# A change to a kernel

A Trainium2 kernel in raw Bass. Each change is traced through the code before it is run; then its result is given, and at the end why.

## The inputs

The reference program's inputs, by name, type and shape:

~~~text
x: float32 [32, 128, 1024]
ctx_4096: float32 [32, 128, 1024]
L0_xattn_Wq: float32 [128, 128]
L0_xattn_bq: float32 [128]
L0_xattn_Wk: float32 [128, 128]
L0_xattn_bk: float32 [128]
L0_xattn_Wv: float32 [128, 128]
L0_xattn_bv: float32 [128]
L0_xattn_Wo: float32 [128, 128]
L0_xattn_bo: float32 [128]
L0_xattn_gn_w: float32 [128]
L0_xattn_gn_b: float32 [128]
L1_xattn_Wq: float32 [1024, 1024]
L1_xattn_Aq: float32 [1024, 16]
L1_xattn_Bq: float32 [16, 1024]
L1_xattn_Wk: float32 [1024, 256]
L1_xattn_Ak: float32 [1024, 16]
L1_xattn_Bk: float32 [16, 256]
L1_xattn_Wv: float32 [1024, 256]
L1_xattn_Av: float32 [1024, 16]
L1_xattn_Bv: float32 [16, 256]
L1_xattn_Wo: float32 [1024, 1024]
L1_xattn_Ao: float32 [1024, 16]
L1_xattn_Bo: float32 [16, 1024]
~~~

## The kernel

This version passes the check below. Parts that the changes do not touch are left out, as marked.

~~~python
from contextlib import ExitStack
import concourse.bass as bass
from concourse import mybir
F32 = mybir.dt.float32
F32R = mybir.dt.float32r
BF16 = mybir.dt.bfloat16
ALU = mybir.AluOpType
ACT = mybir.ActivationFunctionType
AX_X = mybir.AxisListType.X
P = 128
BANK = 512
DMA = 16
def xattn_two_layers(nc, x, ctx_4096, Wq0, bq0, Wk0, bk0, Wv0, bv0, Wo0, bo0, gn_w, gn_b,
# ... lines 14 to 39 left out
    with ExitStack() as ctx:
# ... lines 41 to 78 left out
        lora_cols = {"kv": 2 * KV, "q": HID, "o": HID}
        lora_aT = {m: sb(f"lora_aT_{m}", [P, HID], F32R) for m in ("kv", "o")}
        lora_b = {m: sb(f"lora_b_{m}", [P, lora_cols[m]], F32R) for m in ("kv", "o")}
        lora_a, lora_a3, lora_b3 = {}, {}, {}
        def lora_raw(m):
            lora_a[m] = sb(f"lora_a_{m}", [P, NC, 2 * R])
            lora_a3[m] = sb(f"lora_a3_{m}", [P, NC, P])
            lora_b3[m] = sb(f"lora_b3_{m}", [P, lora_cols[m]])
# ... lines 87 to 102 left out
        att = sb("att", [P, P])
# ... lines 104 to 114 left out
        lora_b["q"] = sb("lora_b_q", [P, HID], F32R)
# ... lines 116 to 119 left out
        for m in ("kv", "q"):
# ... lines 121 to 177 left out
        S = {n: ctx.enter_context(nc.semaphore(n)) for n in (
            "const", "y_in0", "y_in1", "x_in0", "x_in1", "w_raw0", "w_raw1", "w0_in", "bias_in", "cols_in", "lora_in_kv", "lora_in_q", "lora_in_o",
            "wkv_in0", "wkv_in1", "lora_stack_kv", "lora_stack_q", "lora_stack_o", "lora_b_hi", "lora_b_lo", "lora_turn", "lora_hi", "lora_aT",
# ... lines 181 to 184 left out
            "s_mm", "s_sb", "s_max", "s_neg", "s_exp", "s_rec", "att", "n1_mm", "n1", "mix_mm",
            "mix", "mix_hi", "mix_lo", "xbias", "x_hi", "x_lo", "mx_mm", "bn", "agg", "st",
            "st1_mm", "dev", "nm", "st2", "st2_mm", "ve", "pow", "gsc", "gbi", "h", "kv_mm",
            "kv", "kv_keys", "kT_mm", "kT_hi", "kT", "h_out0", "h_out1", "kv_out0", "kv_out1", "stack_ones",
# ... lines 189 to 197 left out
        units = [("kv", c, 0) for c in range(NC)]
# ... lines 199 to 219 left out
        def prep_parts(n):
            m, c, half = units[n]
            raw = raw_piece(n)
            if m == "kv":
# ... lines 224 to 229 left out
        factors = {"kv": ((Ak, 0, Bk, 0), (Av, R, Bv, KV)), "q": ((Aq, 0, Bq, 0),), "o": ((Ao, 0, Bo, 0),)}
        LORA_IN = {"kv": 8 * DMA, "q": 4 * DMA, "o": 11 * DMA}
        LORA_AT = {"kv": 0, "q": 2, "o": 4}
        small_uses = [(("lora", m, h), "lora_aT", LORA_AT[m] + h + 1) for m in ("kv",) for h in range(2)]
# ... lines 234 to 378 left out
        def score_column(k):
            return k % (GB * GB * NQ)
        def log_columns(chunk):
            first = LOG_GROUPS[chunk][0] % GB * GB * NQ
            return slice(first, first + GB * NQ * len(LOG_GROUPS[chunk]))
        def hT_tile(i):
            b, half = divmod(i, 2)
            return [hT[(b // GB + 1) % 2][:, b % GB // 2, part, GROUP * half:GROUP * (half + 1), b % 2 * P:(b % 2 + 1) * P]
                    for part in range(2)]
        def turned(i):
            return bank(turn_bank(i)).rearrange("p (c n) -> p c n", c=GROUP)
        def op_part(m, part):
            return op[m][:, part, :, :].rearrange("p j n -> p (j n)")
        def yT_half(b, half, part):
            return yT[b % 2][:, 4 * half:4 * half + 4, part, :]
        def tensor_program(pe):
            def small_bank(*key):
                if key in small_freed:
                    name, count = small_freed[key]
                    pe.wait_ge(S[name], count)
                return small[key]
            def turn_y(b):
                if b >= B:
                    return
                pe.wait_ge(S[f"y_in{b % 2}"], DMA * (b // 2 + 1))
                if b:
                    pe.wait_ge(S["yT_lo"], 2 * b)
                else:
                    pe.wait_ge(S["const"], CONST["ident"])
                for c in range(NC):
                    m = pe.transpose(banks[0][:, c * P:(c + 1) * P], y_in[b % 2][:, c * P:(c + 1) * P], ident[:])
                    if c % 4 == 3:
                        m.then_inc(S["yT_mm"], 1)
            def stack_lora(m, half):
                pe.wait_ge(S[f"lora_stack_{m}"], 3)
                if m != "kv" and half == 1:
                    pe.wait_ge(S["lora_aT"], LORA_AT[m] + 1)
                ps = small_bank("lora", m, half)
                for c in range(4):
                    t = pe.transpose(ps[:, c * P:(c + 1) * P], lora_a3[m][:, 4 * half + c, :], ident[:])
                t.then_inc(S["lora_turn"], 1)
            def prep_product(n):
# ... lines 421 to 427 stand in the diff
                pe.matmul(ps, lora_aT[m][:, c * P:(c + 1) * P], lora_b[m][:, half * BANK:(half + 1) * BANK],
                          start=True, stop=True).then_inc(S["prep_mm"], 1)
            def turn_layer0():
                pe.wait_ge(S["w0_in"], 3 * DMA)
                for i in range(3):
                    m = pe.transpose(bank(4)[:, i * P:(i + 1) * P], w0_raw[:, i, :], ident[:])
                m.then_inc(S["w0_turn"], 1)
            def spread_biases():
                pe.wait_ge(S["bias_in"], 3 * DMA)
                pe.wait_ge(S["const"], CONST["ones"])
                for i in range(2):
                    m = pe.matmul(bank(5)[:, i * P:(i + 1) * P], ones_row[:], bias_rows[:, i, :], start=True, stop=True)
                m.then_inc(S["bias_spread"], 1)
            def gram_products(b):
                if b:
                    pe.wait_ge(S["gram_m"], b)
                    pe.wait_ge(S["gram_h"], b)
                if units_of(b - 1)[:-1]:
                    pe.wait_ge(S["prep_merged"], units_of(b - 1)[0] + 1)
                if b - 1 in STACKED:
                    pe.wait_ge(S["lora_aT"], LORA_AT[STACKED[b - 1]] + 2)
                for c in range(NC):
                    if c % 4 == 0:
                        pe.wait_ge(S["yT_lo"], 2 * b + c // 4 + 1)
                    m = pe.matmul(bank(3)[:, 0:2 * P], yT[b % 2][:, c, 0, :], yT[b % 2][:, c, :, :],
                                  start=c == 0, stop=c == NC - 1)
                m.then_inc(S["gram_mm"], 1)
            def kv_products(b, chunks):
                for c in chunks:
                    if c == 0 and b:
                        pe.wait_ge(S["kv"], b)
                    if b == 0:
                        pe.wait_ge(S["yT_lo"], c // 4 + 1)
                        pe.wait_ge(S["wkv_lo_dve" if c % 2 else "wkv_lo_pool"], c // 2 + 1)
                    for part, w in ((0, wkv_hi), (0, wkv_lo), (1, wkv_hi)):
                        first = c == 0 and part == 0 and w is wkv_hi
                        m = pe.matmul(bank(2), yT[b % 2][:, c, part, :], w[:, c, :], start=first,
                                      stop=c == NC - 1 and part == 1)
                    if c == NC - 1:
                        m.then_inc(S["kv_mm"], 1)
            def turn_gram(b):
                ps = small_bank("gram", b)
# ... lines 470 to 493 left out
            def n1_product(b):
                ps = small_bank("n1", b)
                pe.wait_ge(S["att"], b + 1)
                pe.matmul(ps[:, 0:P], att[:], woT0, start=True, stop=True).then_inc(S["n1_mm"], 1)
# ... lines 498 to 521 left out
            def turn_h(i):
# ... lines 523 to 530 left out
                else:
                    pe.wait_ge(S["kv"], B)
# ... lines 533 to 642 left out
                if n % 2 == 0:
                    pe.wait_ge(S[f"again_in{n // 2 % 4}"], 2 * DMA * (n // 8 + 1))
                if g == 0:
                    pe.wait_ge(S[f"rows_in{k % 2}"], 3 * DMA * (k // 2 + 1))
                pe.matmul(again_bank(n), k_stack[STACK_ROWS, 2 + k % 2, g, :],
                          again_stack(k)[STACK_ROWS, g, :, :].rearrange("p j n -> p (j n)"),
                          start=True, stop=True).then_inc(S["st_mm"], 1)
            def context(k, w):
                pe.wait_ge(S[f"v_in{k % 2}"], DMA * (k // 2 + 1))
                if k:
                    pe.wait_ge(S["c"], k)
                pe.wait_ge(S["lse_lo"], sum(slot + LOG_ROWS <= w for slot in log_slot.values()))
                pe.wait_ge(S["st_exp"], GQ * (k + 1))
                for g in range(GQ):
                    m = pe.matmul(bank(3)[g * HD:(g + 1) * HD, :], v_in[:, k % 2, g, :],
                                  probT[:, (GQ * k + g) % PROBS, :], start=True, stop=True)
                m.then_inc(S["pv_mm"], 1)
            def keep_on(n):
                for _ in range(n):
                    pe.transpose(bank(3)[:, 3 * P:4 * P], ident[:], ident[:])
            pe.wait_ge(S["const"], CONST["ident"])
            keep_on(14)
            turn_y(0)
            keep_on(4)
            for half in range(2):
                stack_lora("kv", half)
            spread_biases()
            keep_on(6)
            prep_product(0)
            prep_product(1)
            gram_products(0)
            turn_layer0()
            prep_product(2)
            turn_gram(0)
            prep_product(3)
            t1_product(0)
            kv_products(0, (0,))
            prep_product(4)
            score_product(0)
            kv_products(0, (1, 2))
            prep_product(5)
            n1_product(0)
# ... lines 685 to 695 stand in the diff
                kv_products(b, (0,))
                turn_gram(b)
                kv_products(b, (1,))
                mean_product(b - 1)
                t1_product(b)
                if b in STACKED:
                    stack_lora(STACKED[b], 0)
                kv_products(b, (2,))
                var_product(b - 1)
                score_product(b)
                turn_y(b + 1)
                for n in units_of(b)[:-1]:
                    prep_product(n)
                kv_products(b, (3, 4))
                if last:
                    turn_h(0)
                kv_products(b, (5,))
                if b in STACKED:
                    stack_lora(STACKED[b], 1)
                n1_product(b)
                if last:
                    turn_h(1)
                kv_products(b, (6,))
                mix_product(b)
                if last:
                    turn_h(2)
                kv_products(b, (7,))
                turn_k(b - 1)
                for n in units_of(b)[-1:]:
                    prep_product(n)
                if last:
                    turn_h(3)
                mixed_x(b)
            turn_k(B - 1)
            for w in range(END):
                if w in score_at:
                    scores(score_at[w])
                if w < 4:
                    turn_h(turn_at[w])
                if w < 8:
                    project_first(w)
                elif w < QUERY_SLOTS:
# ... lines 738 to 755 left out
        def scalar_program(act):
            def stack_lora(m, half):
                act.wait_ge(S["lora_turn"], LORA_AT[m] + half + 1)
                act.copy(lora_aT[m][:, half * BANK:(half + 1) * BANK], small["lora", m, half]).then_inc(S["lora_hi"], 1)
            def round_factor(m):
                act.wait_ge(S[f"lora_in_{m}"], LORA_IN[m])
                act.copy(lora_b[m][:], lora_b3[m][:]).then_inc(S["lora_b_hi"], 1)
            def round_yT(b, half):
# ... lines 764 to 769 left out
                act.copy(yT_half(b, half, 0), bank(half).rearrange("p (c n) -> p c n", c=4)).then_inc(S["yT_hi"], 1)
            def prep_round(n):
# ... lines 772 to 778 left out
                act.copy(hi, raw).then_inc(S["prep_hi"], 1)
            def out_hi(m, half):
# ... lines 781 to 787 left out
                act.copy(wo[m][0][:, of, :], wo_raw[m][:, of, :]).then_inc(S["wo_hi"], 1)
            def begin_gram(b):
# ... lines 790 to 793 left out
                act.copy(gram_mixed[:], bank(3)[:, P:2 * P]).then_inc(S["gram_m"], 1)
            def turn_layer0():
                act.wait_ge(S["w0_turn"], 1)
                act.copy(w0T[:].rearrange("p a b -> p (a b)"), bank(4)[:, 0:3 * P]).then_inc(S["w0T"], 1)
            def keep_biases():
                act.wait_ge(S["bias_spread"], 1)
                act.copy(bqk[:].rearrange("p a b -> p (a b)"), bank(5)[:, 0:2 * P]).then_inc(S["bqk"], 1)
            def split_x(b):
# ... lines 802 to 804 left out
                act.copy(x_hi[:], x_in[b % 2][:]).then_inc(S["x_hi"], 1)
            def sum_y(b):
# ... lines 807 to 811 left out
                act.activation(lora_aT["kv"][:] if b else x_hi[:], y_in[b % 2][:], ACT.Copy,
# ... lines 813 to 818 left out
            def round_mix(b):
                act.wait_ge(S["mix"], b + 1)
                act.copy(mix_split[:, 0, :], mix[:]).then_inc(S["mix_hi"], 1)
            def softmax0(b):
                act.wait_ge(S["s_neg"], b + 1)
                act.activation(att[:], att[:], ACT.Exp, bias=att_stat[:, 1:2], scale=1.0,
                               accum_out=att_stat[:, 2:3]).then_inc(S["s_exp"], 1)
            def evacuate_n1(b):
# ... lines 827 to 829 left out
                act.copy(n1[:], small["n1", b][:, 0:P]).then_inc(S["n1"], 1)
# ... lines 831 to 835 left out
            def evacuate_kv(b):
# ... lines 837 to 839 left out
                act.copy(kv_sb[b % 2][:, 0:KV].rearrange("p (q d g) -> p q d g", q=NQ, d=HD),
                         bank(2)[:, 0:KV].rearrange("p (q g d) -> p q d g", q=NQ, g=GQ)).then_inc(S["kv_keys"], 1)
                act.copy(kv_sb[b % 2][:, KV:2 * KV], bank(2)[:, KV:2 * KV]).then_inc(S["kv"], 1)
            def evacuate_kT(b):
# ... lines 844 to 846 left out
                act.copy(kT_sb[b % 2][:, :, 0, :], small["kT", b][:, 0:KV].rearrange("p (q t) -> p q t", q=NQ)).then_inc(S["kT_hi"], 1)
            def round_hT(i):
                for name in ("gram_mm", "kv_mm", "ysum", "x_hi", "x_lo"):
                    act.wait_ge(S[name], B - 1 if i < 4 else B)
                act.wait_ge(S["yT_mm"], 2 * (B - 1) if i < 4 else 2 * B)
                act.wait_ge(S["hT_mm"], i + 1)
                act.copy(hT_tile(i)[0], turned(i)).then_inc(S["hT_hi"], 1)
            def exponents(n):
                k, g = score_half(n), n % GQ
                if n == 0:
                    act.wait_ge(S["prep_mm"], N_UNITS)
                if n == GB * GB * NQ * GQ:
                    act.wait_ge(S["lse"], 1)
                act.wait_ge(S["neg"], n + 1)
                for j in range(GROUP):
                    part = score_bank(n)[:, j * P:(j + 1) * P]
                    act.activation(part, part, ACT.Exp, bias=negs[:, n % RING, j:j + 1], scale=SCORE1,
                                   accum_out=sums[:, score_column(k), g, j:j + 1]).then_inc(S["exp"], 1)
            def logarithms(chunk):
                part = sums[:, log_columns(chunk), :, :].rearrange("p h g j -> p (h g j)")
                act.wait_ge(S["exp"], GQ * GROUP * GB * NQ * (LOG_GROUPS[chunk][-1] + 1))
                act.activation(part, part, ACT.Ln).then_inc(S["ln"], 1)
            def probabilities(n):
                k, g = divmod(n, GQ)
                if n == 0:
                    act.wait_ge(S["prep_mm"], N_UNITS)
                    act.wait_ge(S["h"], B)
                if n >= PROBS:
                    act.wait_ge(S["pv_mm"], (n - PROBS) // GQ + 1)
                act.wait_ge(S["st_mm"], n + 1)
                act.activation(probT[:, n % PROBS, :], again_bank(n), ACT.Exp, scale=SCORE1).then_inc(S["st_exp"], 1)
            def evacuate_context(k):
                if k == 0:
                    act.wait_ge(S["hT_mm"], 2 * B)
                if k >= 4:
                    act.wait_ge(S["comb"], 4 * (k // 4 - 1) + (1, 4, 3, 2)[k % 4])
                    act.wait_ge(S["op_lo"], PRODUCTS * (k // 4 - 1) + (5, 6, 4, 7)[k % 4])
                    if k % 4 == 2:
                        act.wait_ge(S["o"], READS * (k // 4 - 1) + 3)
                act.wait_ge(S["pv_mm"], k + 1)
                act.copy(c_sb[:, k % 4, :], bank(3)).then_inc(S["c"], 1)
            def keep_product(pair):
# ... lines 889 to 894 stand in the diff
                stack_lora("kv", half)
            keep_biases()
            sum_y(0)
            act.wait_ge(S["bqk"], 1)
            scale_bias(0)
            prep_round(0)
            begin_gram(0)
            turn_layer0()
            prep_round(1)
            prep_round(2)
            split_x(0)
            softmax0(0)
            prep_round(3)
            evacuate_n1(0)
            prep_round(4)
            round_mix(0)
            round_yT(1, 0)
            prep_round(5)
            round_yT(1, 1)
            prep_round(6)
            prep_round(7)
            sum_y(1)
            evacuate_kv(0)
            for b in range(1, B):
                last = b == B - 1
                if b == 1:
                    begin_gram(b)
                    split_x(b)
                else:
                    split_x(b)
                    begin_gram(b)
                scale_bias(b)
                if b in STACKED:
                    stack_lora(STACKED[b], 0)
                if b - 1 in STACKED:
                    round_factor(STACKED[b - 1])
                if units_of(b - 1) and units_of(b - 1)[-1] < FIRST_O:
                    prep_round(units_of(b - 1)[-1])
                round_yT(b + 1, 0)
                softmax0(b)
                if last:
                    round_hT(0)
                write_h(b - 1)
                round_yT(b + 1, 1)
                if b in STACKED:
                    stack_lora(STACKED[b], 1)
                evacuate_n1(b)
                if last:
                    round_hT(1)
                round_mix(b)
                if last:
                    round_hT(2)
                evacuate_kv(b)
                evacuate_kT(b - 1)
                sum_y(b + 1)
                for n in units_of(b)[:-1]:
                    prep_round(n)
                if last:
                    round_hT(3)
            evacuate_kT(B - 1)
            for w in range(END + 1):
                for n in again_at.get(w - 1, ()):
                    probabilities(n)
                if w - 1 in context_at:
                    evacuate_context(context_at[w - 1])
                pair, i = step_of(w)
                if 0 <= pair < PAIRS and i == 2:
                    keep_product(pair)
                if w - 1 in turn_at and turn_at[w - 1] < 8:
                    round_hT(turn_at[w - 1])
                if w == 4:
                    write_h(B - 1)
                for part in WO_UPPER.get(w, ()):
                    out_hi(*part)
                if w in log_at:
                    logarithms(log_at[w])
                if w in score_at:
                    exponents(score_at[w])
        def vector_program(dve):
            def stack_lora(m, half):
                ps = small["lora", m, half]
                dst = lora_aT[m][:, half * BANK:(half + 1) * BANK]
                dve.wait_ge(S["lora_hi"], LORA_AT[m] + half + 1)
# ... lines 978 to 984 stand in the diff
                if b >= B:
                    return
                dve.wait_ge(S["yT_hi"], 2 * b + half + 1)
                dve.tensor_tensor(yT_half(b, half, 1), bank(half).rearrange("p (c n) -> p c n", c=4),
                                  f32(yT_half(b, half, 0)), ALU.subtract).then_inc(S["yT_lo"], 1)
            def prep_merge(n):
                raw = raw_piece(n)
                if n < FIRST_Q:
                    if n % (NC // 2) == 0:
                        dve.wait_ge(S[f"wkv_in{n // (NC // 2)}"], 2 * DMA)
                else:
                    dve.wait_ge(S[f"w_raw{raw_of(n)}"], raw_in(n))
                dve.wait_ge(S["prep_mm"], n + 1)
                dve.scalar_tensor_tensor(raw, small["prep", n], LORA_SCALE, raw, ALU.mult, ALU.add).then_inc(S["prep_merged"], 1)
            def begin_gram(b):
                if b:
                    dve.wait_ge(S["t1_mm"], b)
                dve.wait_ge(S["gram_m"], b + 1)
                dve.tensor_tensor(gram[:], bank(3)[:, 0:P], gram_mixed[:], ALU.add).then_inc(S["gram_h"], 1)
            def finish_gram(b):
                dve.wait_ge(S["gram_h"], b + 1)
                dve.wait_ge(S["gram_turn"], b + 1)
                dve.tensor_tensor(gram[:], small["gram", b][:, 0:P], gram[:], ALU.add).then_inc(S["gram"], 1)
            def evacuate_t1(b):
                dve.wait_ge(S["ysum"], b + 1)
                dve.wait_ge(S["t1_mm"], b + 1)
                dve.scalar_tensor_tensor(t1[:], bqk[:, 1, :], y_sum[:, b % 2:b % 2 + 1], small["t1", b][:, 0:P],
                                         ALU.mult, ALU.add).then_inc(S["t1"], 1)
            def partition_stats(b):
                dve.wait_ge(S["xbias"], b + 1)
                dve.wait_ge(S["mx_mm"], b + 1)
                for half in range(2):
                    dve.bn_stats(bn[:, half, :], bank(4 + half)).then_inc(S["bn"], 1)
                dve.wait_ge(S["bn"], 2 * (b + 1))
                dve.bn_aggr(mv, bn[:].rearrange("p a b -> p (a b)")).then_inc(S["agg"], 1)
                dve.wait_ge(S["agg"], b + 1)
                dve.tensor_scalar(st, mv[:, 0:1], xbias, None, ALU.add).then_inc(S["st"], 1)
            def deviation(b):
                mean = small["st1", b][:, 0:1]
                dve.wait_ge(S["st1_mm"], b + 1)
                dve.tensor_tensor(dev, st, mean, ALU.subtract).then_inc(S["dev"], 1)
                dve.tensor_tensor(nm, xbias, mean, ALU.subtract).then_inc(S["nm"], 1)
                dve.wait_ge(S["dev"], b + 1)
                dve.tensor_scalar(st2, dev, dev, mv[:, 1:2], ALU.mult, ALU.add).then_inc(S["st2"], 1)
# ... lines 1029 to 1033 left out
            def norm_scale(b):
                dve.wait_ge(S["pow"], b + 1)
                dve.tensor_scalar(gsc, rstd, gnw_col, None, ALU.mult).then_inc(S["gsc"], 1)
                dve.wait_ge(S["nm"], b + 1)
                dve.wait_ge(S["gsc"], b + 1)
                dve.tensor_scalar(gbi, nm, gsc, gnb_col, ALU.mult, ALU.add).then_inc(S["gbi"], 1)
            def softmax0_begin(b):
# ... lines 1041 to 1045 left out
                dve.scalar_tensor_tensor(att[:], small["s", b][:, 0:P], SCORE0, score_bias[:],
                                         ALU.mult, ALU.add).then_inc(S["s_sb"], 1)
                dve.wait_ge(S["s_sb"], b + 1)
                dve.tensor_reduce(att_stat[:, 0:1], att[:], AX_X, ALU.max).then_inc(S["s_max"], 1)
                dve.wait_ge(S["s_max"], b + 1)
                dve.tensor_scalar(att_stat[:, 1:2], att_stat[:, 0:1], -1.0, None, ALU.mult).then_inc(S["s_neg"], 1)
            def softmax0_end(b):
# ... lines 1053 to 1055 left out
                dve.tensor_scalar(att[:], att[:], att_stat[:, 3:4], None, ALU.mult).then_inc(S["att"], 1)
# ... lines 1057 to 1064 left out
            def split_hT(i):
                hi, lo = hT_tile(i)
                if i >= 8:
# ... lines 1068 to 1073 left out
                    dve.tensor_scalar(hi, turned(i), 1.0, None, ALU.mult).then_inc(S["hT_hi"], 1)
# ... lines 1075 to 1080 left out
            def split_q(u):
# ... lines 1082 to 1092 left out
                dve.tensor_scalar(hi, made, 1.0, None, ALU.mult).then_inc(S["q_hi"], 1)
                dve.wait_ge(S["q_hi"], u + 1)
                dve.tensor_tensor(lo, made, f32(hi), ALU.subtract).then_inc(S["q_lo"], 1)
            def maxima(n):
# ... lines 1097 to 1108 left out
                dve.tensor_scalar(negs[:, n % RING, :], largest, -SCORE1, None, ALU.mult).then_inc(S["neg"], 1)
            def log_sums(chunk):
# ... lines 1111 to 1113 left out
                dve.scalar_tensor_tensor(top, part, 1.0 / SCORE1, top, ALU.mult, ALU.add).then_inc(S["lse"], 1)
            def log_split(chunk):
# ... lines 1116 to 1124 left out
                dve.tensor_scalar(hi.bitcast(F32R), rows, 1.0, None, ALU.mult).then_inc(S["lse_hi"], 1)
# ... lines 1126 to 1134 left out
            def split_op(pair, m):
# ... lines 1136 to 1149 left out
                dve.tensor_scalar(op_part(m, 0), tile, 1.0, None, ALU.mult).then_inc(S["op_hi"], 1)
# ... lines 1151 to 1175 left out
                done, products = READS * pair, PRODUCTS * pair
                m1, m2, m3, m4, m5, m6 = (out_bank(pair, m) for m in range(1, PRODUCTS))
                dve.wait_ge(S["o_mm"], products + {1: 1, 2: 2, 3: 3, 4: 3, 5: 4, 6: 4, 7: 5, 8: 5, 9: 5, 10: 6, 11: 7}[which])
                if which == 1:
                    dve.wait_ge(S["h_blk0"], DMA * (pair + 1))
                    dve.wait_ge(S["kept"], pair + 1)
                    to(h_blk[0], c_sb[:, 2, :], h_blk[0][:])
                elif which == 2:
                    dve.wait_ge(S["o"], done + 1)
                    to(h_blk[0], m1, h_blk[0][:])
                elif which == 3:
                    dve.wait_ge(S["op_lo"], products + 3)
                    dve.wait_ge(S["comb"], 4 * (pair + 1))
                    to(s2_sb, m2, c_sb[:, 2, :])
                elif which == 4:
                    dve.wait_ge(S["h_blk1"], DMA * (pair + 1))
                    dve.wait_ge(S["o"], done + 3)
                    to(h_blk[1], s2_sb[:], h_blk[1][:])
                elif which == 5:
                    dve.wait_ge(S["h_blk2"], DMA * (pair + 1))
                    to(h_blk[2], m3, h_blk[2][:])
                elif which == 6:
                    dve.wait_ge(S["o"], done + 4)
                    to(h_blk[1], m3, h_blk[1][:])
                elif which == 7:
                    dve.wait_ge(S["o"], done + 4)
                    to(s2_sb, m4, s2_sb[:])
                elif which == 8:
                    dve.wait_ge(S["o"], done + 7)
                    to(h_blk[2], s2_sb[:], h_blk[2][:])
                elif which == 9:
                    dve.wait_ge(S["h_blk3"], DMA * (pair + 1))
                    dve.wait_ge(S["o"], done + 7)
                    to(h_blk[3], s2_sb[:], h_blk[3][:])
                elif which == 10:
                    dve.wait_ge(S["o"], done + 6)
                    to(h_blk[1], m5, h_blk[1][:])
                else:
                    dve.wait_ge(S["o"], done + 9)
                    to(h_blk[3], m6, h_blk[3][:])
            dve.wait_ge(S["const"], CONST["zero_kv"])
            dve.wait_ge(S["lora_in_kv"], LORA_IN["kv"])
# ... lines 1218 to 1225 stand in the diff
                raw, hi, lo = prep_parts(n)
                dve.wait_ge(S["prep_hi"], n + 1)
                dve.tensor_tensor(lo, raw, f32(hi), ALU.subtract).then_inc(S["wkv_lo_dve"], 1)
            rest_yT(0, 0)
            for half in range(2):
                stack_lora("kv", half)
            rest_yT(0, 1)
            prep_merge(0)
            dve.wait_ge(S["const"], CONST["mask"])
            dve.wait_ge(S["bias_in"], 3 * DMA)
            dve.tensor_scalar(bq_scaled[:], bq_col, SCORE0 * L, None, ALU.mult).then_inc(S["bq_scaled"], 1)
            dve.wait_ge(S["bqk"], 1)
            dve.wait_ge(S["bq_scaled"], 1)
            dve.scalar_tensor_tensor(score_bias[:], bqk[:, 1, :], bq_scaled[:], score_bias[:],
                                     ALU.mult, ALU.add).then_inc(S["score_bias"], 1)
            prep_merge(1)
            begin_gram(0)
            finish_gram(0)
            prep_merge(2)
            evacuate_t1(0)
            prep_lower(1)
            softmax0_begin(0)
# ... lines 1248 to 1262 stand in the diff
                partition_stats(b - 1)
                begin_gram(b)
                finish_gram(b)
                deviation(b - 1)
                evacuate_t1(b)
                norm_factors(b - 1)
                if b in STACKED:
                    stack_lora(STACKED[b], 0)
                softmax0_begin(b)
                norm_scale(b - 1)
                rest_yT(b + 1, 0)
                softmax0_end(b)
                for n in units_of(b)[:-1]:
                    prep_merge(n)
                if b - 1 in STACKED:
                    rest_factor(STACKED[b - 1], 0)
                rest_yT(b + 1, 1)
                if b in STACKED:
                    stack_lora(STACKED[b], 1)
                if b - 1 in STACKED:
                    rest_factor(STACKED[b - 1], 1)
                last = b == B - 1
                if last:
                    split_hT(0)
                if last:
                    split_hT(1)
                add_mix(b)
                rest_mix(b)
                if last:
                    split_hT(2)
                rest_kT(b - 1)
                for n in units_of(b)[-1:]:
                    prep_merge(n)
                if last:
                    split_hT(3)
            rest_kT(B - 1)
            partition_stats(B - 1)
            for w in range(END + 1):
                if w in score_at:
                    maxima(score_at[w])
                if w - 1 in turn_at:
# ... lines 1304 to 1349 left out
        def gpsimd_program(pool):
            pool.memset(lora_b3["kv"][:], 0.0)
            pool.memset(lora_a3["kv"][:], 0.0).then_inc(S["const"], 1)
# ... lines 1353 to 1364 left out
            pool.memset(ones_row[:], 1.0).then_inc(S["const"], 1)
            pool.memset(minus_half[:], -0.5)
            pool.memset(ones_avg[:], 1.0 / P).then_inc(S["const"], 1)
            for m in ("q", "o"):
                pool.memset(lora_b3[m][:], 0.0)
                pool.memset(lora_a3[m][:], 0.0).then_inc(S["const"], 1)
            def prep_rest(n):
                raw, hi, lo = prep_parts(n)
                pool.wait_ge(S["prep_hi"], n + 1)
                pool.tensor_tensor(lo, raw, f32(hi), ALU.subtract).then_inc(S["wkv_lo_pool" if n < FIRST_Q else "prep_lo"], 1)
            def out_sum(made, a, b):
                for c in range(GROUP):
                    done = pool.tensor_tensor(made[:, c, :], a[:, c, :], b[:, c, :], ALU.subtract)
                done.then_inc(S["wo_mix"], 1)
            def out_weights():
                b11, b12, b22, b21 = w_blk
                used = NC * (NG - 1)
                for i in range(2):
                    pool.wait_ge(S[f"wo_in{i}"], DMA)
                pool.wait_ge(S["q_mm"], used + 2)
                out_sum(w_sum[3], b12, b11)
                pool.wait_ge(S["wo_in2"], DMA)
                pool.wait_ge(S["wo_mix"], 1)
                out_sum(b12, b22, b12)
                pool.wait_ge(S["q_mm"], used + 3)
                out_sum(w_sum[2], b22, w_sum[3])
                pool.wait_ge(S["wo_in3"], DMA)
                pool.wait_ge(S["q_mm"], used + 4)
                pool.wait_ge(S["wo_mix"], 3)
                out_sum(w_sum[6], b21, w_sum[2])
            def power(b):
                pool.wait_ge(S["ve"], b + 1)
                pool.tensor_tensor(rstd, ve, minus_half[:], ALU.pow).then_inc(S["pow"], 1)
            def stack_lora(m):
                stack = S[f"lora_stack_{m}"]
                pool.wait_ge(S["const"], CONST[f"zero_{m}"])
                pool.wait_ge(S[f"lora_in_{m}"], LORA_IN[m])
                for q in range(3):
                    pool.tensor_scalar(lora_a3[m][:, :, 32 * q:32 * q + R], lora_a[m][:, :, 0:R], 1.0, None,
                                       ALU.mult).then_inc(stack, 1)
            def lower_x(b):
                pool.wait_ge(S["x_hi"], b + 1)
# ... lines 1407 to 1412 stand in the diff
            stack_lora("q")
            for b in range(1, B):
                lower_x(b)
                if units_of(b - 1) and units_of(b - 1)[-1] < FIRST_O:
                    prep_rest(units_of(b - 1)[-1])
                power(b - 1)
                if b == 1:
                    stack_lora("o")
                for n in units_of(b)[:-1]:
                    prep_rest(n)
            power(B - 1)
            pool.wait_ge(S["prep_mm"], N_UNITS)
            pool.wait_ge(S["h"], B)
            pool.memset(k_stack[LSE_ROWS, :, :, :].bitcast(F32), -1.0).then_inc(S["stack_ones"], 1)
            pool.wait_ge(S["stack_ones"], 1)
            out_weights()
        def sync_program(sp):
            def load_lora_a(m):
                for a, first, b, col in factors[m]:
                    if m == "o":
                        rows = a.rearrange("(q g j d) r -> q g d j r", q=NQ, g=GQ, j=GROUP)
                        for q in range(NQ):
                            for g in range(GQ):
                                sp.dma_start(lora_a[m][g * HD:(g + 1) * HD, q * GROUP:(q + 1) * GROUP, first:first + R],
                                             rows[q, g]).then_inc(S["lora_in_o"], DMA)
                    else:
                        sp.dma_start(lora_a[m][:, :, first:first + R],
                                     a.rearrange("(c p) r -> p c r", p=P)).then_inc(S[f"lora_in_{m}"], DMA)
            def load_lora_b(m):
                sp.wait_ge(S["const"], CONST[f"zero_{m}"])
                for a, first, b, col in factors[m]:
                    for q in range(3):
                        sp.dma_start(lora_b3[m][32 * q + first:32 * q + first + R, col:col + b.shape[1]],
                                     b).then_inc(S[f"lora_in_{m}"], DMA)
            def load_y(b):
                if b >= B:
                    return
                if b >= 2:
                    sp.wait_ge(S["yT_mm"], 2 * (b - 1))
                    sp.wait_ge(S["ysum"], b - 1)
                sp.dma_start(y_in[b % 2][:], ctx_4096[b]).then_inc(S[f"y_in{b % 2}"], DMA)
            def load_x(b):
# ... lines 1455 to 1488 left out
            def write_kv(b):
                sp.wait_ge(S["kv"], b + 1)
# ... lines 1491 to 1556 left out
                sp.wait_ge(S[f"lse_out{chunk}"], DMA)
                sp.dma_start(f32(again_stack(k)[LSE_ROWS, :, :, :]).rearrange("a g j n -> a (g j) n"),
                             lse_dram[group, of * HEADS:(of + 1) * HEADS].rearrange("r a n -> a r n")).then_inc(
                                 S[f"rows_in{k % 2}"], DMA)
            def load_values(k):
                b, q = divmod(k, NQ)
                if k >= 2:
                    sp.wait_ge(S["pv_mm"], k - 1)
                sp.dma_start(v_in[:, k % 2, :, :], v_dram[b][:, q * P:(q + 1) * P].rearrange(
                    "p (g d) -> p g d", g=GQ)).then_inc(S[f"v_in{k % 2}"], DMA)
            def put_log(chunk):
                groups = LOG_GROUPS[chunk]
                tile = lse_rows if chunk >= 2 else lse_first
                sp.wait_ge(S["lse_lo"], chunk + 1)
                sp.dma_start(lse_dram[groups[0]:groups[-1] + 1].rearrange("e p a n -> p e a n"),
                             tile[:, 0:len(groups), :, :]).then_inc(S[f"lse_out{chunk}"], DMA)
            def load_wo(i):
                for tile in range(2):
                    sp.wait_ge(S[f"wo_out{tile}"], raw_out(N_UNITS - 2 + tile))
                sp.wait_ge(S["q_mm"], NC * (NG - 1))
                sp.dma_start(w_blk[i][:], wo_dram[i]).then_inc(S[f"wo_in{i}"], DMA)
            def block_of(pair, i):
                return 2 * pair + i // 2, slice((0, 1, 1, 0)[i] * BANK, ((0, 1, 1, 0)[i] + 1) * BANK)
            def load_block(pair, i):
                if pair >= PAIRS:
                    return
                b, of = block_of(pair, i)
                if pair:
                    sp.wait_ge(S[f"out{i}"], DMA * pair)
                else:
                    sp.wait_ge(S[f"q_out{i // 2}"], 2 * DMA * NC * NG // 4)
                sp.dma_start(h_blk[i][:], h_dram[b][:, of]).then_inc(S[f"h_blk{i}"], DMA)
            def write_block(pair, i):
                b, of = block_of(pair, i)
                sp.wait_ge(S["o"], READS * pair + BLOCK_DONE[i])
                sp.dma_start(out[b][:, of], h_blk[i][:]).then_inc(S[f"out{i}"], DMA)
            load_lora_a("kv")
            load_y(0)
            load_lora_b("kv")
            def load_wkv(i):
                chunks = slice(i * NC // 2, (i + 1) * NC // 2)
                sp.dma_start(wkv_raw[:, chunks, 0:KV],
# ... lines 1599 to 1608 stand in the diff
            load_x(0)
            sp.dma_start(wv0[:], Wv0).then_inc(S["cols_in"], DMA)
            for col, src in ((bv_col, bv0), (bo_col, bo0), (gnw_col, gn_w), (gnb_col, gn_b)):
                sp.dma_start(col, src.rearrange("(n a) -> n a", a=1)).then_inc(S["cols_in"], DMA)
            load_y(1)
            load_lora_a("q")
            load_lora_b("q")
            load_raw(FIRST_Q)
            load_raw(FIRST_Q + 1)
            load_lora_a("o")
            load_lora_b("o")
            for b in range(B):
                load_y(b + 2)
                load_x(b + 1)
                if b == B - 3:
                    sp.wait_ge(S["prep_mm"], FIRST_O)
                    load_h(0)
                    load_h(1)
                if b and units_of(b - 1):
                    finish_unit(units_of(b - 1)[-1])
                if b:
                    write_h(b - 1)
                if b == B - 1:
                    load_h(2)
                    load_h(3)
                if b:
                    write_kv(b - 1)
                for n in units_of(b)[:-1]:
                    finish_unit(n)
            write_kv(B - 1)
            for w in range(END + 2):
                pair, i = step_of(w)
                if w == 4:
                    write_h(B - 1)
                    for b in range(GB, GB + 2):
                        load_h(b)
                if w - 1 in turn_at and turn_at[w - 1] % 2 and turn_at[w - 1] >= 8:
                    b = turn_at[w - 1] // 2 + 2
                    if b < B:
                        load_h(b)
                if w == 8:
                    finish_unit(N_UNITS - 1)
# ... lines 1651 to 1728 left out
~~~

## The check

Each version is built for the chip and then run in the instruction-level simulator with its race detector on. The run must end, and the outputs must be finite and agree with the reference within bounds. A version can fail by a data race, a semaphore race, a deadlock, NaN or inf, wrong values, a read of memory that it has not written, or a refusal by the build. The simulator fills memory that was never written with NaN and refuses most reads of bytes that still belong to an earlier tile. The race detector takes semaphore waits and drains, with what follows from them, as order. Queue order serves between TensorE's matmuls and transposes, except in the row-tile case below; on another engine it does not order a compute instruction's write after an earlier compute instruction's read, whatever the distance. It also counts as data races, when nothing orders them, two engines on one PSUM bank and 32-partition quadrant, reads included; two matmuls from different row tiles of one tiling mode into one bank and quadrant; and two Pool instructions in which different Q7 cores both read or both write the same 16 partitions, the cores being counted from each operand's start partition. A wait on an engine's compute instruction covers its earlier compute instructions. Most reads of SBUF or PSUM bytes last written under another tensor's name are refused, padding included.

## Change 1, to the kernel above

~~~diff
--- before.py
+++ after.py
@@ -421,7 +421,7 @@
                 m, c, half = units[n]
                 ps = small_bank("prep", n)
                 if m == "kv":
-                    pe.wait_ge(S["lora_stack_kv"], 5)
+                    pe.wait_ge(S["lora_stack_kv"], 4)
                 else:
                     pe.wait_ge(S["lora_b_lo"], 4 if m == "o" else 2)
                 pe.wait_ge(S["lora_aT"], LORA_AT[m] + 2)
@@ -685,11 +685,9 @@
             prep_product(6)
             mix_product(0)
             turn_y(1)
-            kv_products(0, (3,))
             prep_product(7)
-            kv_products(0, (4,))
             mixed_x(0)
-            kv_products(0, (5, 6, 7))
+            kv_products(0, (3, 4, 5, 6, 7))
             for b in range(1, B):
                 gram_products(b)
                 last = b == B - 1
@@ -889,6 +887,8 @@
                 act.wait_ge(S["op_lo"], PRODUCTS * pair + 4)
                 act.wait_ge(S["o_mm"], PRODUCTS * pair + 1)
                 act.copy(c_sb[:, 2, :], out_bank(pair, 0)).then_inc(S["kept"], 1)
+            act.wait_ge(S["lora_in_kv"], LORA_IN["kv"])
+            act.copy(lora_b["kv"][:], lora_b3["kv"][:]).then_inc(S["lora_b_hi"], 1)
             for half in range(2):
                 round_yT(0, half)
             for half in range(2):
@@ -978,7 +978,7 @@
                 dve.tensor_tensor(dst[32:64, :], ps[32:64, :], f32(dst[32:64, :]), ALU.subtract).then_inc(S["lora_aT"], 1)
             def rest_factor(m, half):
                 of = slice(half * BANK, (half + 1) * BANK)
-                dve.wait_ge(S["lora_b_hi"], 1 + (m == "o"))
+                dve.wait_ge(S["lora_b_hi"], 2 + (m == "o"))
                 dve.tensor_tensor(lora_b[m][64:96, of], lora_b3[m][64:96, of], f32(lora_b[m][64:96, of]),
                                   ALU.subtract).then_inc(S["lora_b_lo"], 1)
             def rest_yT(b, half):
@@ -1218,8 +1218,7 @@
             for q in range(3):
                 dve.tensor_scalar(lora_a3["kv"][:, :, 32 * q:32 * q + 2 * R], lora_a["kv"][:, :, 0:2 * R], 1.0, None,
                                   ALU.mult).then_inc(S["lora_stack_kv"], 1)
-            dve.tensor_scalar(lora_b["kv"][:], lora_b3["kv"][:], 1.0, None, ALU.mult).then_inc(S["lora_stack_kv"], 1)
-            dve.wait_ge(S["lora_stack_kv"], 4)
+            dve.wait_ge(S["lora_b_hi"], 1)
             dve.tensor_tensor(lora_b["kv"][64:96, :], lora_b3["kv"][64:96, :], f32(lora_b["kv"][64:96, :]),
                               ALU.subtract).then_inc(S["lora_stack_kv"], 1)
             def prep_lower(n):
@@ -1248,15 +1247,15 @@
             prep_merge(3)
             softmax0_end(0)
             prep_merge(4)
-            prep_lower(3)
+            prep_merge(5)
             dve.wait_ge(S["cols_in"], 5 * DMA)
             add_mix(0)
-            prep_merge(5)
+            prep_merge(6)
             rest_mix(0)
-            prep_merge(6)
+            prep_lower(3)
             rest_yT(1, 0)
+            prep_merge(7)
             prep_lower(5)
-            prep_merge(7)
             rest_yT(1, 1)
             prep_lower(7)
             for b in range(1, B):
@@ -1407,6 +1406,7 @@
                 pool.tensor_tensor(x_lo[:], x_in[b % 2][:], f32(x_hi[:]), ALU.subtract).then_inc(S["x_lo"], 1)
             prep_rest(0)
             prep_rest(2)
+            pool.wait_ge(S["att"], 1)
             lower_x(0)
             prep_rest(4)
             prep_rest(6)
@@ -1599,10 +1599,10 @@
                              Wk.rearrange("(c p) n -> p c n", p=P)[:, chunks, :]).then_inc(S[f"wkv_in{i}"], DMA)
                 sp.dma_start(wkv_raw[:, chunks, KV:2 * KV],
                              Wv.rearrange("(c p) n -> p c n", p=P)[:, chunks, :]).then_inc(S[f"wkv_in{i}"], DMA)
-            load_wkv(0)
             for row, src in ((0, bq0), (1, bk0)):
                 sp.dma_start(bias_rows[:, row, :], src.rearrange("(a n) -> a n", a=1)).then_inc(S["bias_in"], DMA)
             sp.dma_start(bq_col, bq0.rearrange("(n a) -> n a", a=1)).then_inc(S["bias_in"], DMA)
+            load_wkv(0)
             for i, src in enumerate((Wq0, Wk0, Wo0)):
                 sp.dma_start(w0_raw[:, i, :], src).then_inc(S["w0_in"], DMA)
             load_wkv(1)
~~~

### Trace

1. Hunks in order.
- PE `prep_product`: for "kv" the wait on `lora_stack_kv` goes from 5 to 4.
- PE prologue: `kv_products(0, (3,))` and `(4,)` move behind `mixed_x(0)`. This touches bank 2, `wkv_lo_dve` and `wkv_lo_pool`.
- ACT prologue: a new wait on `lora_in_kv` and a copy `lora_b3["kv"]` to `lora_b["kv"]`, adding 1 to `lora_b_hi`.
- DVE `rest_factor`: threshold `1 + (m == "o")` becomes `2 + (m == "o")`.
- DVE prologue: the rounding into `lora_b["kv"]` is removed, and `lora_stack_kv` 4 becomes `lora_b_hi` 1.
- DVE prologue: merges 5, 6 and 7 move earlier, `prep_lower(3)` moves behind `rest_mix(0)`, and `prep_lower(5)` moves behind merge 7.
- Pool: a wait `att` >= 1 before `lower_x(0)`.
- SP: `load_wkv(0)` goes after the three bias loads.

2. Count of `lora_stack_kv`. The loop `for q in range(3)` gives 1, 2, 3. The removed `tensor_scalar` gave 4 and the `tensor_tensor` gave 5. Now the `tensor_tensor` on rows 64:96 gives 4. `pe.wait_ge(S["lora_stack_kv"], 3)` in `stack_lora` still means the three `lora_a3` writes. The new 4 in `prep_product` means the low part is written. All increments come from DVE in its queue order, so no other increment can supply an earlier count.

3. Does count 4 also cover the ACT write of `lora_b["kv"]`, which the matmul reads on all 128 partitions? DVE executes `dve.wait_ge(S["lora_b_hi"], 1)` before the `tensor_tensor` whose increment is the fourth. ACT copy, then DVE, then PE is a chain of completions. It closes. The DVE in-place write on rows 64:96 is likewise after the ACT write.

4. Is `lora_b3["kv"]` complete when ACT reads it? ACT waits `LORA_IN["kv"] = 8 * DMA`. `load_lora_a("kv")` posts 2 and `load_lora_b("kv")` posts 2 times 3 = 6, so 8 is the full total and all eight transfers have landed. The Trainium skill's DMA page says that only the full count means this, and the full total is what is awaited.
The rows that no DMA writes come from `pool.memset(lora_b3["kv"][:], 0.0)`. ACT has no wait on `const`, unlike DVE. However, `load_lora_b` begins with `sp.wait_ge(S["const"], CONST["zero_kv"])`, and the full count needs its six transfers. The next memset carries the increment, and a wait on it covers the earlier Pool instruction. ACT is therefore ordered after the memset through SP.

5. Count of `lora_b_hi`. ACT increments at the new copy (1), `round_factor("q")` (2) and `round_factor("o")` (3). The LORA_AT values 2 and 4 put q before o. `rest_factor` asks 2 for q and 3 for o, which matches. Had it stayed at 1, q's wait would have been met by the new copy; the diff moved it. `lora_b_lo` still reaches 2 and 4 by two halves each.

6. Operand legality. The ACT copy has the same form as `round_factor`, F32 SBUF to F32R SBUF, and ScalarE reads and writes SBUF. The DVE `tensor_tensor` has both inputs starting at partition 64, one quadrant.

7. Does the early ACT wait block anything needed for its own input? `lora_in_kv` depends on SP's first instructions and Pool's first two memsets. SP issues `load_lora_a`, `load_y(0)`, `load_lora_b` with only the `const` wait. No ACT product is upstream, so there is no cycle. DVE waits `lora_b_hi` 1 before `rest_yT(0, 0)`; ACT issues the copy before `round_yT(0, 0)`, so both advance.

8. Pool's `att` >= 1. Pool has already passed `prep_rest(0)` and `prep_rest(2)`, giving `wkv_lo_pool` 2. What leads to `att` 1: `score_product(0)` on PE, `softmax0_begin(0)`, ACT `softmax0(0)`, merge 3, `softmax0_end(0)`. PE before the score needs `kv_products(0, (0,))`, with `wkv_lo_pool` 1, available. ACT before `softmax0(0)` has `split_x(0)` and `prep_round(2)`, which feed Pool and do not wait on its later work as far as printed. The mask used by `score_bias` is a Pool constant from before this point. `lower_x(0)` is thus late, not circular. The increments of `att` come from one engine.

9. DVE order against PE and ACT. DVE now runs merge 3, softmax end, merge 4, merge 5, `add_mix(0)`, merge 6, `rest_mix(0)`, lower 3, `rest_yT(1,0)`, merge 7, lower 5, `rest_yT(1,1)`, lower 7.
- Merge 5 needs `prep_mm` 6; PE issues `prep_product(5)` before `n1_product(0)`, and `n1` needs only `att` 1.
- Merge 6 needs `prep_mm` 7; `prep_product(6)` precedes `mix_product(0)`. Its small bank can only be held by an earlier PE use: the two kv halves of `stack_lora`, prep 0 to 5, gram, t1 or s, all evacuated before DVE reaches merge 6, or n1, evacuated by ACT after `prep_round(3)`, which needs at most merge 3.
- `rest_mix(0)` needs `mix_hi`; ACT reaches `round_mix(0)` after `prep_round(4)`, and merge 4 and `add_mix(0)` are already issued.
- Lower 3 needs `prep_hi` 4, which precedes that on ACT.
- `rest_yT(1,0)` needs `yT_hi` 3 from `round_yT(1,0)`, fed by `turn_y(1)`, which needs `yT_lo` 2.
- Merge 7 needs `prep_mm` 8. `prep_product(7)` follows `turn_y(1)`, and any bank owner before it, prep 6 or mix included, is already evacuated.
- Lower 5 needs `prep_hi` 6, `rest_yT(1,1)` needs `yT_hi` 4, and lower 7 needs `prep_hi` 8. ACT issues `prep_round(5)`, `round_yT(1,1)`, 6, 7 in that order, each fed by something DVE has passed.
No circle appears.

10. PE after the move. `mixed_x(0)` needs the mix halves and x halves. `rest_mix(0)` does not depend on kv chunks 3 or 4. Then c = 3 asks `wkv_lo_dve` 2 (lowers 1, 3), c = 4 asks `wkv_lo_pool` 3 (`prep_rest(4)`), c = 5 asks 3, c = 6 asks Pool 4, c = 7 asks DVE 4. Lower order stays 1, 3, 5, 7, so the counts name the right chunks.

11. Did the moved waits cover an unlisted read? The old c = 4 wait on Pool came after `lower_x(0)` in Pool order, so it implied `x_lo` for `mixed_x(0)`. The body of `mixed_x` is left out. It also serves every later b, where the kv waits are skipped (`if b == 0`), so later trips would need their own `x_lo` order. Nothing printed shows this cover being needed. Bank 2 accumulates from `start=first` at c = 0 to c = 7, and the interposed matmuls go to other banks; `partition_stats` reads banks 4 and 5.

12. Scratch use: `sum_y(1)` writes `lora_aT["kv"]`, read by `prep_product(7)`. ACT issues it after `prep_round(7)`, whose input is merge 7, which waits `prep_mm` 8. The body of `prep_round` is left out, but the PE and ACT order here is unchanged. Merges touch separate chunks of `wkv_raw`, and `wkv_in1` is awaited at n = 4, before 5, 6 and 7.

13. SP move: the bias loads and `load_wkv(0)` carry no waits, and `bias_in` 3 and `wkv_in0` 2 keep their totals. It changes timing only.

14. Weighing. No fault was found in counts, order or cycles. The riskiest new access is the ACT read of `lora_b3["kv"]` without a `const` wait, closed by `sp.wait_ge(S["const"], CONST[f"zero_{m}"])` ahead of transfers inside the full count. The next is the matmul read of `lora_b["kv"]`, closed by `dve.wait_ge(S["lora_b_hi"], 1)`. What remains is a left-out line that uses the old counts. The forecast is that the version passes.

Verdict before the run: it passes the check (chance of passing: 88 in 100).

### Result

The version passed the check. It also gave the right result on a Trainium2 chip.

## Why change 1 passed

A near version failed with a semaphore race:

~~~text
SemaphoreRace: PE (I-192) waits for semaphore $115 lora_stack_kv >= 3, which can be met by DVE (I-13235) (incremented it to 1), DVE (I-13236) (incremented it to 2), DVE (I-13237) (incremented it to 3) and also by DVE (I-13235) (incremented it to 1), DVE (I-13236) (incremented it to 2), Activation (I-9563) (incremented it to 4): on hardware the wait may pass after either.
~~~

From that version to this one:

~~~diff
--- before.py
+++ after.py
@@ -422,5 +422,5 @@
                 ps = small_bank("prep", n)
                 if m == "kv":
-                    pe.wait_ge(S["lora_stack_kv"], 5)
+                    pe.wait_ge(S["lora_stack_kv"], 4)
                 else:
                     pe.wait_ge(S["lora_b_lo"], 4 if m == "o" else 2)
@@ -889,5 +889,5 @@
                 act.copy(c_sb[:, 2, :], out_bank(pair, 0)).then_inc(S["kept"], 1)
             act.wait_ge(S["lora_in_kv"], LORA_IN["kv"])
-            act.copy(lora_b["kv"][:], lora_b3["kv"][:]).then_inc(S["lora_stack_kv"], 1)
+            act.copy(lora_b["kv"][:], lora_b3["kv"][:]).then_inc(S["lora_b_hi"], 1)
             for half in range(2):
                 round_yT(0, half)
@@ -979,5 +979,5 @@
             def rest_factor(m, half):
                 of = slice(half * BANK, (half + 1) * BANK)
-                dve.wait_ge(S["lora_b_hi"], 1 + (m == "o"))
+                dve.wait_ge(S["lora_b_hi"], 2 + (m == "o"))
                 dve.tensor_tensor(lora_b[m][64:96, of], lora_b3[m][64:96, of], f32(lora_b[m][64:96, of]),
                                   ALU.subtract).then_inc(S["lora_b_lo"], 1)
@@ -1219,5 +1219,5 @@
                 dve.tensor_scalar(lora_a3["kv"][:, :, 32 * q:32 * q + 2 * R], lora_a["kv"][:, :, 0:2 * R], 1.0, None,
                                   ALU.mult).then_inc(S["lora_stack_kv"], 1)
-            dve.wait_ge(S["lora_stack_kv"], 4)
+            dve.wait_ge(S["lora_b_hi"], 1)
             dve.tensor_tensor(lora_b["kv"][64:96, :], lora_b3["kv"][64:96, :], f32(lora_b["kv"][64:96, :]),
                               ALU.subtract).then_inc(S["lora_stack_kv"], 1)
~~~

The easiest place to break was the count on `lora_stack_kv`. PE's `stack_lora` has `pe.wait_ge(S["lora_stack_kv"], 3)`, meant for the three DVE copies into `lora_a3["kv"]`. The near version let the ACT copy add to that semaphore too. Its message names the result: `lora_stack_kv >= 3` can be met by DVE's three increments, or by two of them plus the Activation's. PE could then transpose `lora_a3` before the third copy had landed. That harm on a chip is likely but not run.

Here the copy ends in `.then_inc(S["lora_b_hi"], 1)`, so every increment of `lora_stack_kv` comes from DVE in order: 1, 2, 3 for the copies, 4 for the subtract. In the kernel before the change all five came from DVE.

The moved rounding stays ordered. DVE takes `dve.wait_ge(S["lora_b_hi"], 1)` before the fourth increment, and PE's product waits for 4. `rest_factor` now asks 2 and 3, because the new copy takes the first count of `lora_b_hi`.

The rule, from the message: a wait must not be reachable by different sets of increments in which one engine's unordered increment stands in for another's.

The trace in hindsight. The forecast was right. Step 2 decided it: "All increments come from DVE in its queue order" is what the near version broke. Steps 3 and 5 close the other two counts, 4 and 2/3. Step 5's order of q before o rests on the left-out `STACKED`. Step 8 on the mask and `split_x(0)`, step 9 on the map of small banks, and step 11 on the left-out `mixed_x` and its banks are likewise unseen. The pass settles, for the simulator, step 11's doubt that the old chunk 4 wait had covered `x_lo`, and step 12's doubt about `prep_round`; the chip run shows a right result only.

To carry over. When a step moves to another engine, list every wait on the semaphore it increments: a lower threshold meant for the old engine's work can be met early by the newcomer. If it joins another semaphore instead, raise that one's later thresholds.
